# A change to a kernel

A Trainium2 kernel in raw Bass for eight cores. Each change is traced through the code before it is run; then its result is given, and at the end why.

## The inputs

From the reference program:

~~~python
kernel_name = 'mk_vit_tower_cls_d2_tok_img768_r4_a4e19a'
~~~

The reference program's inputs, by name, type and shape, before any split over the cores:

~~~text
x: float32 [16, 3, 128, 128]
cls_tok: float32 [1, 1, 192]
L0_tok_ln1_g: float32 [768]
L0_tok_ln1_b: float32 [768]
L0_tok_W: float32 [768, 192]
L0_tok_b: float32 [192]
L0_tok_ln2_g: float32 [192]
L0_tok_ln2_b: float32 [192]
L0_attn_Wq: float32 [192, 192]
L0_attn_Wk: float32 [192, 192]
L0_attn_Wv: float32 [192, 192]
L0_attn_Wo: float32 [192, 192]
L0_ffn_attn_q: float32 [4, 192, 768]
L0_ffn_attn_k: float32 [4, 192, 768]
L0_ffn_attn_v: float32 [4, 192, 768]
L0_ffn_attn_o: float32 [4, 768, 192]
L0_ffn_ffn_wi: float32 [4, 192, 768]
L0_ffn_ffn_wo: float32 [4, 768, 192]
L0_ffn_ln1: float32 [4, 192]
L0_ffn_ln2: float32 [4, 192]
L0_ffn_ln_f: float32 [192]
L0_ffn_rel_emb: float32 [32, 12]
L0_ffn_gate_w: float32 [2, 192, 8]
L0_ffn_moe_w1: float32 [2, 8, 192, 768]
L0_ffn_moe_w2: float32 [2, 8, 768, 192]
L1_attn_sc_token: float32 [1, 196, 192]
L1_attn_W_qkv: float32 [192, 576]
L1_attn_W_proj: float32 [192, 192]
L1_attn_b_proj: float32 [192]
L1_ffn_w_fc_sh: float32 [192, 192]
L1_ffn_w_proj_sh: float32 [192, 192]
L1_ffn_w1: float32 [8, 192, 192]
L1_ffn_w2: float32 [8, 192, 192]
L1_ffn_router_w: float32 [8, 192]
L1_ffn_balance_bias: float32 [8]
~~~

## The kernel

This version passes the check below. Parts that the changes do not touch are left out, as marked.

~~~python
import numpy as np
import concourse.bass as bass
from concourse import mybir
from contextlib import ExitStack
F32 = mybir.dt.float32
U32 = mybir.dt.uint32
ALU = mybir.AluOpType
ACT = mybir.ActivationFunctionType
AX = mybir.AxisListType
CORES = 8
ALL_IMAGES, SIDE, PATCH, COLORS = 16, 8, 16, 3
IMAGES = ALL_IMAGES // CORES
NP = SIDE * SIDE
N = NP + 1
T = IMAGES * N
D, D0, D1 = 192, 128, 64
PIX = PATCH * PATCH * COLORS
PJ = PIX // 128
HEADS, DH, DK = 12, 16, 64
HP = 32
HG = 128 // HP
NG = HEADS // HG
F, FC = 768, 6
FH = FC // 2
HB = HEADS // 2
LAYERS, E = 4, 8
EPS5, EPS6 = 1e-5, 1e-6
MOE_LAYERS = (1, 3)
SC = 196
SCH = SC // 2
KEYS = SC + N
KT = 3
NBUCKETS, MAX_DISTANCE = 32, 128
BK = 128 // NBUCKETS
BGROUPS = -(-N // BK)
BSPLIT = (0, (BGROUPS + 1) // 2, BGROUPS)
W = PJ * D
RING = 20
WARM_UP = 18
VEC = {}
# ... lines 41 to 46 left out
NVEC = _at
ENTRIES = [("tok", W), ("a_qv", 3 * D * 2), ("a_k", 2 * HP * HEADS), ("a_o", 2 * D)]
# ... lines 49 to 55 left out
LOADS = ["tok", "a_qv", "a_k"]
# ... lines 57 to 65 left out
A_O_PARTS = 5 * HG + HG
PARTS = {"a_qv": 3, "a_o": A_O_PARTS, "b_sc": 3, "b_o": 3, "shared": 8, **{f"pair{_p}": 3 for _p in range(E // 2)}}
OUTS = {name: k for k, name in enumerate(["a", *(f"{_m}{_l}" for _l in range(LAYERS) for _m in "of"), "b", "r"])}
ENTRY = {name: k for k, (name, _) in enumerate(ENTRIES)}
LOAD = {name: k for k, name in enumerate(LOADS)}
ARRIVED = {name: 16 * sum(PARTS.get(LOADS[j], 1) for j in range(k % RING, k + 1, RING)) for name, k in LOAD.items()}
HALVED = {name: k for k, name in enumerate([*(f"f{_l}" for _l in MOE_LAYERS), "r"])}
def bucket_one_hot():
    rel = np.arange(N - 1, -N, -1)
    nb, exact = NBUCKETS // 2, NBUCKETS // 4
    n = np.abs(rel)
    scale = np.float32(np.log(MAX_DISTANCE / exact))
    large = exact + (np.log(np.maximum(n, 1).astype(np.float32) / np.float32(exact)) / scale
                     * np.float32(nb - exact)).astype(np.int32)
    bucket = (rel > 0) * nb + np.where(n < exact, n, np.minimum(large, nb - 1))
    hot = (np.arange(NBUCKETS)[:, None] == bucket[None, :]).astype(np.float32)
    return np.concatenate([np.pad(hot, ((0, 0), (b, 0)))[:, :2 * N - 1] for b in range(BK)], 0)
def constants():
    p = np.arange(128)
    ident = p[:, None] == p[None, :]
    halves = p[:, None] % D1 == p[None, :] % D1
    causal = np.where(np.arange(N)[None, :] >= p[:, None], 1.0, 0.5)
    return np.concatenate([ident, halves, causal], 1).astype(np.float32)
def spreads():
    sel = np.zeros((E, E + E // 2, 128), np.float32)
    for e in range(E):
        sel[e, e] = 1
        sel[e, E + e // 2, e % 2 * D1:e % 2 * D1 + D1] = 1
    return sel.reshape(E, -1)
class Count:
    def __init__(self, sem, per, start=0):
        self.sem, self.per, self.start = sem, per, start
    def at(self, step, n):
        return self.start + step * self.per + n
def wait(eng, c, step, n):
    if c.at(step, n) > 0:
        eng.wait_ge(c.sem, c.at(step, n))
def vit_tower(nc, a, out):
    ctx = ExitStack()
    with ctx:
        def sb(name, shape, dt=F32):
            return ctx.enter_context(nc.sbuf_tensor(name, shape, dt))
        def sem(name):
            return ctx.enter_context(nc.semaphore(name))
        def count(name, per=1, start=0):
            return Count(sem(name), per, start)
# ... lines 112 to 114 left out
        ident, halves, causal = cst[:, 0:128], cst[:, 128:256], cst[0:N, 256:256 + N]
# ... lines 116 to 123 left out
        ln_rstd = sb("ln_rstd", [128, T])
# ... lines 125 to 154 left out
        rq = sb("rq", [N, IMAGES])
# ... lines 156 to 158 left out
        def part(p, *shape):
            n = int(np.prod(shape))
            x = big[0:p, cut[0]:cut[0] + n]
            cut[0] += n
            assert cut[0] <= big.shape[1], cut
            names = "abcd"[:len(shape)]
            return x.rearrange(f"p ({' '.join(names)}) -> p {' '.join(names)}",
                               **dict(zip(names, shape))) if len(shape) > 1 else x
        P = part(N, 2, IMAGES, HB * N)
        PT = part(128, 2, IMAGES, HB * N)
# ... lines 169 to 173 left out
        X = part(128, PIX)
# ... lines 175 to 198 left out
        bank = ctx.enter_context(nc.psum_tensor("bank", [128, 8, 512], F32))
        def vecs(name, k=0, n=1):
            return vec[:, VEC[name][0] + k:VEC[name][0] + k + n]
# ... lines 202 to 269 left out
        b_qkv = sem("b_qkv")
        b_rq = sem("b_rq")
        b_qa, b_qd, b_kd, b_vd = (sem(f"b_{x}") for x in ("qa", "qd", "kd", "vd"))
# ... lines 273 to 287 left out
        def over(x, n):
            return x.unsqueeze(1).broadcast_to([x.shape[0], n, x.shape[1]])
        def chunks(x, n):
            return x[:, 0:n * T].rearrange("p (j t) -> p j t", j=n)
        A_SCORES, A_Y, A_SUMS = (4, 0), (4, 6), (5, 7)
        UNITS = [(h, i) for h in range(2) for i in range(IMAGES)]
        VBANK = ((4, 5), (6, 7))
        V_DONE = ((v_act, 1), (v_act, 2), (v_dve, 1), (v_act, 3))
        BU = HB * IMAGES
        PAIRS = [(0, g, k) for k in range(2) for g in range(NG)] + [(1, g, k) for g in range(NG) for k in range(2)]
        AHEAD = 3
        SPREAD_BANKS = (6, 7, 2, 3)
        HIDDEN = [((p, k), (p + 1, k), (p + k, 2)) for p in range(0, E // 2, 2) for k in range(2)]
        GROUPS = [(i, g) for i in range(IMAGES) for g in range(NG)]
# ... lines 302 to 330 left out
        def undivided(u):
            return PAIRS[u][2] == 0
        def transposed_bank(u):
            return 6 if u < BU - AHEAD else 2 * (u % AHEAD)
        def heads_of(u):
            i, g, k = PAIRS[u]
            return [(g * HG + x, slice(x * HP, (x + 1) * HP)) for x in (k, k + 2)]
        def context(i, g0=0, g1=NG):
            return yT[:, g0:g1, i * N:(i + 1) * N], bank[:, 7, (i * NG + g0) * N:(i * NG + g1) * N].rearrange("p (g n) -> p g n", g=g1 - g0)
        NORMED = ((0, 0, NG), (1, 0, NG - 1), (1, NG - 1, NG))
        R_BANKS = (6, 1, 3)
# ... lines 342 to 348 left out
            def twice(x):
                return x[:, D0:D].unsqueeze(1).broadcast_to([x.shape[0], 2, D1])
            def two(x):
                return x.rearrange("p (r c) -> p r c", r=2)
# ... lines 353 to 409 left out
        NVECS = 32
        DENSE = 3
        def slot(e):
            return 2 * (e // 2 % 2) + e % 2
        def loaded(eng, name):
            k = LOAD[name]
            eng.wait_ge(s_w[k % RING], ARRIVED[name])
            return ring[:, k % RING, :]
        @block.gpsimd
        def _(pool):
# ... lines 420 to 441 left out
            def times_gain(gain, layer):
                for c in range(2):
                    pool.tensor_scalar(ug_next[:, c, :], uT[:, c, :], vecs(gain, 2 * layer + c), None,
                                       ALU.mult).then_inc(n_next.sem, 1)
# ... lines 446 to 455 left out
                def by_head(u, x, op):
                    h, i = UNITS[u]
                    p = P[:, h, i, :].rearrange("p (h k) -> p h k", h=HB)
                    return pool.tensor_tensor(p, p, x[:, i, h * HB:(h + 1) * HB].unsqueeze(2).broadcast_to([N, HB, N]), op)
                def subtracted(u):
                    wait(pool, p_max, layer, u + 1)
                    by_head(u, mx, ALU.add).then_inc(p_sub.sem, 1)
# ... lines 463 to 478 left out
            pool.wait_ge(c_mem, 6)
            pool.memset(v[:, :, 0:2 * HEADS * HP].rearrange("p i (h d) -> p i h d", d=HP)[:, :, :, DH:DH + 1], 1.0).then_inc(c_mem, 1)
            wait(pool, y_0, OUTS[f"f{LAYERS - 1}"], 1)
            pool.memset(bP[:, :, :, KEYS:], 0.0)
            pool.tensor_copy(pick.rearrange("p (x c) -> p x c", x=HG), ident[:, DH::HP].unsqueeze(2).broadcast_to([128, HG, HP])).then_inc(c_mem, 1)
            for k in range(2):
                i, g0, g1 = NORMED[k]
# ... lines 486 to 493 left out
        def _(act):
            act.dma_start(X[:, 0:PIX // 2], a["patches"][:, 0:PIX // 2]).then_inc(s_x[0], 16)
            steps = [0]
            def power_of(dst, src, power, bias, scale, signal):
                steps[0] += 1
                act.activation(dst, src, ACT.Ln, bias=bias, scale=scale).then_inc(a_step, 1)
                act.wait_ge(a_step, steps[0])
                act.activation(dst, dst, ACT.Exp, scale=power).then_inc(signal, 1)
            def inverse_root(dst, src, eps, signal, scale=1.0):
                power_of(dst, src, -0.5, eps[:, :], scale, signal.sem)
            act.wait_ge(c_eps, 3)
            def ready(function):
                act.activation(unused[:, :], eps5[:, :], function)
# ... lines 507 to 511 left out
            for j in range(3):
                act.activation(Xt[:, j, :], bank[:, 0, j * 128:(j + 1) * 128], ACT.Identity,
                               scale=vecs("ln1_g", j), bias=vecs("ln1_b", j)).then_inc(t_xa, 1)
            wait(act, t_var, 1, 1)
            inverse_root(rs[:, :], mv[:, 1:2], eps5, t_rs)
            act.wait_ge(t_yt, 1)
            act.activation(hT[:, 0, :].rearrange("p (i n) -> p i n", n=N)[:, :, 1:N],
                           bank[:, 3, 0:128].rearrange("p (i n) -> p i n", n=NP), ACT.Identity,
                           scale=vecs("ln2_g"), bias=vecs("ln2_b")).then_inc(t_ha, 1)
            for s in range(2):
                act.wait_ge(t_bias, s + 1)
                k0, k1 = BSPLIT[s] * BK, min(N, BSPLIT[s + 1] * BK)
                act.activation(bias[:, :, k0:k1], bank[0:N, s, 0:(k1 - k0) * HEADS].rearrange("p (k h) -> p h k", h=HEADS),
                               ACT.Copy).then_inc(t_bev, 1)
            def column_root(layer, eps, scale=1.0):
                wait(act, n_ms, layer, 2)
                inverse_root(rcol[:, :], bank[0:N, 5, 0:IMAGES], eps[0:N], n_rc, scale=scale)
            def ln_block(k):
                for c in range(2):
                    wait(act, l_xc, k, c + 1)
                    act.activation(sq[:, c, :], xc[:, c, :], ACT.Square).then_inc(l_sq.sem, 1)
                wait(act, l_var, k, 1)
                if k == 1:
                    inverse_root(rstd[:, :], bank[:, 7, 0:T], eps56, n_rs, scale=1.0 + EPS6)
                    column_root(0, eps56, scale=1.0 + EPS6)
                inverse_root(ln_rstd[:, :], bank[:, 7, 0:T], eps5, l_rs)
            def own_blocks(heads, src, signal):
                for h in heads:
                    r = slice(h * HP, (h + 1) * HP)
                    act.activation(qz[r, :, :, h * N:(h + 1) * N],
                                   src[r, 0:NG * T].rearrange("p (g i n) -> p g i n", g=NG, i=IMAGES),
                                   ACT.Copy).then_inc(signal, 1)
            ln_block(0)
            act.wait_ge(c_mem, 1)
            for i in range(IMAGES):
                act.wait_ge(a_s, i + 1)
                act.activation(aP[:, i].rearrange("p g (x q) -> p x g q", x=HG),
                               bank[0:N, A_SCORES[i]:A_SCORES[i] + HG, 0:NG * N].rearrange("p x (g q) -> p x g q", g=NG), ACT.Square,
                               scale=DH ** -0.5, bias=ones[0:N, 0:1]).then_inc(a_sqr, 1)
            for i in range(IMAGES):
                act.wait_ge(a_z, i + 1)
                power_of(aR[:, i, :], bank[:, A_SUMS[i], 0:NG * N], -1.0, 0.0, 1.0, a_r)
            ln_block(1)
            def t5_squares(layer, which):
                for c in range(2):
                    wait(act, n_u, *((layer, 1 + c) if which else (layer - 1, 3 + c)))
                    act.activation(sq[:, c, :], uT[:, c, :], ACT.Square).then_inc(n_sq.sem, 1)
            def t5_norm(layer, which):
                t5_squares(layer, which)
                t5_root(layer, which)
            def t5_root(layer, which):
                wait(act, n_ms, layer, 1 + 2 * which)
                inverse_root(rstd[:, :], bank[:, 6 if which else 7, 0:T], eps6, n_rs)
                if not which and layer < LAYERS:
                    column_root(layer, eps6)
            def exp(layer, u):
                h, i = UNITS[u]
                wait(act, p_sub, layer, u + 1)
                act.activation(P[:, h, i, :], P[:, h, i, :], ACT.Exp).then_inc(p_exp.sem, 1)
            for layer in range(LAYERS):
# ... lines 572 to 575 left out
                for h in range(2):
                    wait(act, q_full, layer, h + 1)
                    act.activation(qT[:, h * FH:(h + 1) * FH, :], chunks(bank[:, h], FH), ACT.Copy).then_inc(q_ev.sem, 1)
                def values(u):
                    h, i = UNITS[u]
                    wait(act, v_full, layer, 2 * i + h + 1)
                    act.activation(v[0:N, i, h * HB * DK:(h + 1) * HB * DK], bank[0:N, VBANK[h][i], 0:HB * DK], ACT.Copy,
                                   scale=rcol[:, i:i + 1]).then_inc(v_act.sem, 1)
                def inverse_sums(u):
                    wait(act, c_full, layer, u + 1)
                    power_of(cR[:, u, :], bank[:, 4 + u, FH * N:2 * FH * N], -1.0, 0.0, 1.0, c_inv.sem)
                wait(act, n_rc, layer, 1)
                for u in range(3):
                    exp(layer, u)
                values(0)
                exp(layer, 3)
                values(1)
                values(3)
                for u in range(4):
                    inverse_sums(u)
                if layer not in MOE_LAYERS:
                    t5_squares(layer, 1)
                    wait(act, f_up, layer, 1)
                    act.activation(hid[:, 0, 0:FH, :], chunks(bank[:, 4], FH), ACT.Relu).then_inc(f_ev0.sem, 1)
                    t5_root(layer, 1)
                else:
# ... lines 602 to 606 left out
                    def spread_weights(k):
                        n = min(3, E - 3 * k)
                        wait(act, g_bc, m, k + 1)
                        act.activation(cwb[:, 3 * k:3 * k + n, :], chunks(bank[:, 6 + k % 2], n), ACT.Copy).then_inc(g_bev.sem, 1)
                    for e in range(E):
                        for s in range(2):
                            wait(act, e_up, m, 2 * e + s + 1)
                            if e == 3:
                                wait(act, f_dn, m, 1)
                            elif e > 3:
                                wait(act, e_dn, m, e - 3)
                            act.activation(hid[:, slot(e), s * FH:(s + 1) * FH, :],
                                           chunks(bank[:, (0, 4)[e % 2] + s], FH), ACT.Gelu).then_inc(e_act.sem, 1)
                        if e != 1 and e < 4:
                            spread_weights(e and e - 1)
                    ready(ACT.Ln)
            t5_norm(LAYERS, 0)
            act.wait_ge(c_mem, 7)
            for g in range(NG):
                act.wait_ge(b_sc, 1)
                for i in range(IMAGES):
                    act.activation(kcat[:, g, i, 0:SC], bank[:, g, 0:SC], ACT.Copy).then_inc(b_sca, 1)
            ln_block(2)
            act.wait_ge(b_qkv, 2)
            own_blocks((0, 2), bank[:, 6], b_qa)
            act.wait_ge(b_qkv, 3)
            act.activation(rq[:, :], bank[0:N, 7, IMAGES * D:IMAGES * D + IMAGES], ACT.Copy, scale=DH ** -0.5).then_inc(b_rq, 1)
            act.wait_ge(b_rq, 1)
            def exps(u):
                i, s = u // HB, 2 * (u % HB)
                act.wait_ge(b_mx, u + 1)
                for k in range(2):
                    last = act.activation(bP[:, i, s + k, 0:KEYS], bank[0:N, 2 * (u % AHEAD) + k, 0:KEYS], ACT.Exp,
                                          scale=rq[:, i:i + 1] if undivided(u) else 1.0, bias=mx[:, i, s + k:s + k + 1])
                last.then_inc(b_ex, 1)
            def inverse(k):
                i, g0, g1 = NORMED[k]
                act.wait_ge(b_sum, k + 1)
                power_of(bR[:, g0:g1, i * N:(i + 1) * N], bank[:, R_BANKS[k], 0:(g1 - g0) * N].rearrange("p (g n) -> p g n", g=g1 - g0), -1.0, 0.0, 1.0, b_inv)
            for u in range(AHEAD):
                exps(u)
            for u in range(0, BU, 2):
                act.wait_ge(b_pt, u + 1)
                act.activation(bPT[:, 0].rearrange("p t n -> p (t n)"), bank[0:SCH, transposed_bank(u), 0:KT * 2 * N],
                               ACT.Copy).then_inc(b_pa, 1)
                for k in (u + AHEAD, u + AHEAD + 1):
                    if k < BU:
                        exps(k)
                if u == BU - 4:
                    inverse(0)
            inverse(1)
            inverse(2)
            for c in range(2):
                wait(act, l_xc, 3, c + 1)
                act.activation(sq[:, c, :], xc[:, c, :], ACT.Square).then_inc(l_sq.sem, 1)
            act.wait_ge(r_log, 1)
            power_of(rcol[:, :], bank[0:N, 5, 2 * IMAGES * E:2 * IMAGES * E + IMAGES], -0.5, eps5[0:N], 1.0, r_col)
            act.wait_ge(r_col, 1)
            for i in range(IMAGES):
                act.activation(lg[:, i, :], bank[0:N, 5, i * E:(i + 1) * E], ACT.Exp, scale=rcol[:, i:i + 1]).then_inc(r_exp, 1)
            wait(act, l_var, 3, 1)
            power_of(rstd[:, :], bank[:, 7, 0:T], -1.0, eps5[:, :], 1.0, r_rs)
            for p in range(E // 2 + 1):
                act.wait_ge(r_up, p + 1)
                n = 3 if p else 2
                act.activation(r2[:, p, 0:n, :], chunks(bank[:, p], n), ACT.Relu).then_inc(r_rel, 1)
                act.wait_ge(r_rel, p + 1)
                act.activation(r2[:, p, 0:n, :], r2[:, p, 0:n, :], ACT.Square).then_inc(r_sqr, 1)
        @block.vector
        def _(dve):
            steps = [0]
            def step(ins):
                steps[0] += 1
                ins.then_inc(v_step, 1)
                dve.wait_ge(v_step, steps[0])
# ... lines 682 to 710 left out
            def divided(layer):
                wait(dve, n_rs, layer, 2)
                wait(dve, n_ug, layer, 4)
                for c in range(2):
                    dve.tensor_tensor(xn[:, c, :], ug[:, c, :], rstd[:, :], ALU.mult).then_inc(g_xn.sem, 1)
            def ln_block(k, meanwhile=None):
                wait(dve, l_mean, k, 1)
                for c in range(2):
                    dve.tensor_tensor(xc[:, c, :], hT[:, c, :], bank[:, 6, 0:T], ALU.subtract).then_inc(l_xc.sem, 1)
                if meanwhile:
                    meanwhile()
                if k == 1:
                    wait(dve, l_xc, k, 2)
                    for c in range(2):
                        dve.tensor_scalar(ug[:, c, :], xc[:, c, :], vecs("t5_ln1", c), None, ALU.mult).then_inc(n_ug.sem, 1)
                wait(dve, l_rs, k, 1)
                dve.tensor_tensor(uT[:, :, :], xc[:, :, :], over(ln_rstd[:, :], 2), ALU.mult).then_inc(l_done.sem, 1)
            def copy_halves(name, b):
                wait(dve, y_half, HALVED[name], 1)
                dve.tensor_copy(half_y[:, :], bank[:, b + 1, 0:T]).then_inc(y_copy.sem, 1)
# ... lines 731 to 733 left out
            dve.wait_ge(a_k, 1)
            dve.tensor_tensor(k3, chunks(bank[:, 1], NG), over(ln_rstd[:, :], NG), ALU.mult).then_inc(a_kd, 1)
            dve.wait_ge(a_q, 1)
            dve.tensor_tensor(q3.rearrange("p (g t) -> p g t", g=NG), chunks(bank[:, 0], NG), over(ln_rstd[:, :], NG),
                              ALU.mult).then_inc(a_qr, 1)
            dve.wait_ge(a_v, 1)
            dve.wait_ge(c_mem, 3)
            dve.tensor_copy(vp[:, :, :, 0:DH], bank[0:N, 2, 0:IMAGES * D].rearrange("p (i h d) -> p i h d", i=IMAGES, h=HEADS)
                            ).then_inc(a_vd, 1)
            for i in range(IMAGES):
# ... lines 744 to 762 left out
                def add():
                    dve.tensor_tensor(uT[:, c, :], uT[:, c, :], src, ALU.add).then_inc(n_u.sem, 1)
# ... lines 765 to 774 left out
            def biased(layer, u):
                h, i = UNITS[u]
                wait(dve, s_full, layer, u + 1)
                dve.scalar_tensor_tensor(P[:, h, i, :], bank[0:N, u, 0:HB * N], rcol[:, i:i + 1],
                                         bias[:, h * HB:(h + 1) * HB, :].rearrange("p h k -> p (h k)"),
                                         ALU.mult, ALU.add).then_inc(p_add.sem, 1)
            def largest(layer, u):
                h, i = UNITS[u]
                wait(dve, p_add, layer, u + 1)
                dve.tensor_reduce(mx[:, i, h * HB:(h + 1) * HB], P[:, h, i, :].rearrange("p (h k) -> p h k", h=HB), AX.X, ALU.max,
                                  negate=True).then_inc(p_max.sem, 1)
            def best_two(src, found=None):
                for i in range(IMAGES):
                    last = dve.max(top[:, i, :], src[:, i, :])
                step(last)
                if found:
                    found()
                for i in range(IMAGES):
                    last = dve.max_index(idx[:, i, :], top[:, i, :], src[:, i, :])
                step(last)
                step(dve.tensor_copy(idf[:, :, :], idx[:, :, :]))
            def one_hot(i, place, then, op, dst):
                if place:
                    return dve.tensor_scalar(dst[:, i, :], iot[:, i, :], idf[:, i, 1:2], then, ALU.is_equal, op)
                return dve.scalar_tensor_tensor(dst[:, i, :], iot[:, i, :], idf[:, i, 0:1], then, ALU.is_equal, op)
            dve.wait_ge(t_bev, 2)
            for layer in range(LAYERS):
# ... lines 802 to 809 left out
                def transposed(u):
                    h, i = UNITS[u]
                    wait(dve, pt_full, layer, u + 1)
                    dve.tensor_copy(PT[0:N, h, i, :], bank[0:N, u, 0:HB * N]).then_inc(pt_ev.sem, 1)
                def contexts(u):
                    h, i = UNITS[u]
                    wait(dve, c_inv, layer, u + 1)
                    dve.tensor_tensor(cT[:, h * FH:(h + 1) * FH, i * N:(i + 1) * N],
                                      bank[:, 4 + u, 0:FH * N].rearrange("p (j n) -> p j n", j=FH),
                                      cR[:, u, :].rearrange("p (j n) -> p j n", j=FH), ALU.mult).then_inc(c_ev.sem, 1)
                for u in range(4):
                    biased(layer, u)
                    largest(layer, u)
                transposed(0)
                transposed(1)
# ... lines 825 to 882 left out
            def shared_values():
                dve.wait_ge(b_sc, 2)
                dve.tensor_copy(vsp[:, :, :, 0:DH], bank[0:SCH, 5, 0:2 * D].rearrange("p (j h d) -> p j h d", j=2, h=HEADS)
                                ).then_inc(b_scd, 1)
            ln_block(2, shared_values)
            dve.wait_ge(b_qkv, 1)
            def by_token(r):
                x = ln_rstd[r, :].rearrange("p (i n) -> p i n", i=IMAGES).unsqueeze(1)
                return x.broadcast_to([x.shape[0], NG, IMAGES, N])
            dve.tensor_tensor(kcat[:, :, :, SC:KEYS], bank[:, 4, 0:NG * T].rearrange("p (g i n) -> p g i n", g=NG, i=IMAGES),
                              by_token(slice(0, 128)), ALU.mult).then_inc(b_kd, 1)
            dve.wait_ge(b_qkv, 2)
            for h in (1, 3):
                r = slice(h * HP, (h + 1) * HP)
                dve.scalar_tensor_tensor(qz[r, :, :, h * N:(h + 1) * N],
                                         bank[r, 6, 0:NG * T].rearrange("p (g i n) -> p g i n", g=NG, i=IMAGES), DH ** -0.5,
                                         by_token(slice(h * HP, (h + 1) * HP)), ALU.mult, ALU.mult).then_inc(b_qd, 1)
            def largest(u):
                i, s = u // HB, 2 * (u % HB)
                dve.wait_ge(b_s, u + 1)
                b0 = 2 * (u % AHEAD)
                m = mx[:, i, s:s + 2]
                last = dve.tensor_reduce(m, bank[0:N, b0:b0 + 2, 0:KEYS], AX.X, ALU.max, negate=True)
                if undivided(u):
                    step(last)
                    dve.wait_ge(b_rq, 1)
                    last = dve.tensor_scalar(m, m, rq[:, i:i + 1], None, ALU.mult)
                last.then_inc(b_mx, 1)
            def raw(k):
                dve.wait_ge(b_y, (HB, 2 * HB - 2)[k])
                dve.tensor_copy(*context(*NORMED[k])).then_inc(b_raw, 1)
            largest(0)
            dve.wait_ge(b_qkv, 3)
            dve.tensor_copy(vp[:, :, :, 0:DH], bank[0:N, 7, 0:IMAGES * D].rearrange("p (i h d) -> p i h d", i=IMAGES, h=HEADS)
                            ).then_inc(b_vd, 1)
            for u in range(1, AHEAD):
                largest(u)
            for u in range(BU):
                if u + AHEAD < BU:
                    largest(u + AHEAD)
                if u % 2:
                    if u == BU - 1:
                        raw(1)
                    dve.wait_ge(b_pt, u + 1)
                    dve.tensor_copy(bPT[:, 1].rearrange("p t n -> p (t n)"), bank[0:SCH, transposed_bank(u), 0:KT * 2 * N]).then_inc(b_pd, 1)
                if u == HB:
                    raw(0)
            i, g0, g1 = NORMED[2]
            dve.wait_ge(b_y, BU)
            dve.wait_ge(b_inv, 3)
            y, x = context(i, g0, g1)
            dve.tensor_tensor(y, x, bR[:, g0:g1, i * N:(i + 1) * N], ALU.mult).then_inc(b_end, 1)
            for c in range(2):
                wait(dve, (y_0, y_1)[c], OUTS["b"], 1)
                dve.scalar_tensor_tensor(hT[:, c, :], bank[:, c, 0:T], vecs("b_proj", c), hT[:, c, :],
                                         ALU.add, ALU.add).then_inc(b_res, 1)
            dve.wait_ge(b_res, 2)
            wait(dve, l_mean, 3, 1)
            for c in range(2):
                dve.tensor_tensor(xc[:, c, :], hT[:, c, :], bank[:, 6, 0:T], ALU.subtract).then_inc(l_xc.sem, 1)
            dve.wait_ge(r_exp, IMAGES)
            step(dve.tensor_scalar(lg[:, :, :], lg[:, :, :], 1.0, None, ALU.add))
            step(dve.reciprocal(lg[:, :, :], lg[:, :, :]))
            step(dve.tensor_tensor(cw, lg[:, :, :], over(vecs("balance", 0, E)[0:N], IMAGES), ALU.add))
# ... lines 947 to 970 left out
        def _(pe):
            def mm(dst, lhs, rhs, start, stop):
                return pe.matmul(dst, lhs, rhs, start=start, stop=stop)
            def both_chunks(dst, w0, w1, x, start=True, stop=True):
                mm(dst, w0, x[:, 0, :], start, False)
                return mm(dst, w1, x[0:D1, 1, :], False, stop)
            def chunk1(b, terms, start=True, stop=True, at=0):
                for j, (w, x) in enumerate(terms):
                    half = (at + j) % 2
                    r = slice(half * D1, (half + 1) * D1)
                    last = mm(bank[r, b + 1, 0:T], w[:, D0:D], x, start and j < 2, stop and j >= len(terms) - 2)
                return last
            def chunk0(b, terms, start=True, stop=True):
                for j, (w, x) in enumerate(terms):
                    last = mm(bank[:, b, 0:T], w[:, 0:D0], x, start and j == 0, stop and j == len(terms) - 1)
                return last
            def add_halves(name, b):
                wait(pe, y_copy, HALVED[name], 1)
                mm(bank[:, b + 1, 0:T], halves, half_y[:, :], True, True).then_inc(y_1.sem, 1)
            def whole(b, w, x, at, n):
                for j in range(at, at + n):
                    last = mm(bank[:, b, 0:T], w[:, j * 128:(j + 1) * 128], x[:, j, :], j == 0, j == FC - 1)
                return last
            def back(name, b, w, x, n):
                for c, y in enumerate((y_0, y_1)):
                    for k in range(n):
                        at = (2 * k + c) * D0
                        last = mm(bank[:, b + c, 0:T], w[:, at:at + D0], x[:, k, :], k == 0, k == n - 1)
                    last.then_inc(y.sem, 1)
            def blocks(w, x, n):
                return [(w[:, j * D:(j + 1) * D], x[:, j, :]) for j in range(n)]
            def moments(b, x):
                mm(bank[:, b, 0:T], mean_of[:, :], x[:, 0, :], True, False)
                return mm(bank[:, b, 0:T], mean_half[:, :], x[:, 1, :], False, True)
            def column_moments(layer):
                for i in range(IMAGES):
                    n, dst = slice(i * N, (i + 1) * N), bank[0:N, 5, i:i + 1]
                    mm(dst, sq[:, 0, n], mean_of[:, 0:1], True, False)
                    last = mm(dst, sq[:, 1, n], mean_half[:, 0:1], False, True)
                last.then_inc(n_ms.sem, 1)
            def keep_warm(n, b):
                for k in range(n):
                    mm(bank[:, b, 0:128], mean_of[:, :], mean_of[:, :], True, True)
            pe.wait_ge(c_mean, 2)
            keep_warm(WARM_UP, 7)
            pe.wait_ge(s_vec, NVECS)
            for s in range(2):
                pe.wait_ge(t_xn, s + 1)
                for c in range(3):
                    j = 3 * s + c
                    last = pe.transpose(bank[:, s, c * 128:(c + 1) * 128], Xn[:, j * 128:(j + 1) * 128], ident)
                last.then_inc(t_tr, 1)
            w = loaded(pe, "tok")
            mm(bank[:, 2, 0:D], ident, vecs("tok_b", 0, D), True, False)
            for j in range(PJ):
                if j < 3:
# ... lines 1027 to 1032 left out
            for s in range(2):
# ... lines 1034 to 1037 left out
                last.then_inc(t_bias, 1)
            keep_warm(4, 5)
            pe.wait_ge(t_yn, 2)
            for c in range(2):
                last = pe.transpose(bank[:, 3 + c, 0:128], yn[:, c * 128:(c + 1) * 128], ident)
            last.then_inc(t_yt, 1)
            keep_warm(3, 5)
            def ln_mean(k):
                moments(6, hT).then_inc(l_mean.sem, 1)
            def ln_var(k):
                wait(pe, l_sq, k, 2)
                moments(7, sq).then_inc(l_var.sem, 1)
            pe.wait_ge(c_cls, 2)
            pe.wait_ge(t_ha, 1)
            pe.wait_ge(t_hd, 1)
            ln_mean(0)
            keep_warm(3, 5)
            def keys_and_queries(bk, wk, bq, wq, x, norm, signals):
                n = HEADS * HP
                for g in range(NG):
                    mm(bank[:, bk, g * T:(g + 1) * T], wk[:, g * 128:(g + 1) * 128], x[:, 0, :], g == 0, False)
                ln_var(norm)
                for g in range(NG):
                    mm(bank[:, bq, g * T:(g + 1) * T], wq[:, g * 128:(g + 1) * 128], x[:, 0, :], g == 0, False)
                for g in range(NG):
                    at, end = slice(n + g * 128, n + (g + 1) * 128), g == NG - 1
                    last_k = mm(bank[:, bk, g * T:(g + 1) * T], wk[0:D1, at], x[0:D1, 1, :], False, end)
                    last_q = mm(bank[:, bq, g * T:(g + 1) * T], wq[D1:128, at], x[D1:128, 1, :], False, end)
                last_k.then_inc(signals[0], 1)
                last_q.then_inc(signals[1], 1)
            def values(b, w):
                for i in range(IMAGES):
                    dst, n = bank[0:N, b, i * D:(i + 1) * D], slice(i * N, (i + 1) * N)
                    mm(dst, uT[:, 0, n], w[:, 0:D], True, False)
                    last = mm(dst, uT[:, 1, n], w[:, D:2 * D], False, True)
                return last
            w, wk = loaded(pe, "a_qv"), loaded(pe, "a_k")
            wait(pe, l_xc, 0, 2)
            pe.wait_ge(t_bev, 2)
            keys_and_queries(1, wk, 0, w, xc, 0, (a_k, a_q))
            wait(pe, l_done, 0, 1)
            values(2, w[:, 2 * HEADS * HP:]).then_inc(a_v, 1)
            pe.wait_ge(a_qr, 1)
            pe.wait_ge(a_kd, 1)
            for i in range(IMAGES):
                if i:
                    pe.wait_ge(a_vd, 1)
                for g in range(NG):
                    for x in range(HG):
                        r = slice(x * HP, (x + 1) * HP)
# ... lines 1088 to 1090 left out
            pe.wait_ge(a_sqr, 1)
            keep_warm(4, 7)
            for i in range(IMAGES):
                pe.wait_ge(a_p, i + 1)
# ... lines 1095 to 1101 left out
                last.then_inc(a_y, 1)
                keep_warm(3 - i, (7, 3)[i])
            w = loaded(pe, "a_o")
            keep_warm(4, 3)
            pe.wait_ge(a_yd, IMAGES)
            back("a", 0, w, ayT, NG)
            keep_warm(3, 3)
            pe.wait_ge(a_res, 2)
            ln_mean(1)
            keep_warm(5, 3)
            def project0(w, x, b, s, among=None):
                for j in range(FH):
                    if among and j == 1:
                        among()
                    k = s * FH + j
                    mm(bank[:, b, j * T:(j + 1) * T], w[:, k * 128:(k + 1) * 128], x[:, 0, :], j == 0, False)
            def project1_both(w, x, b, signal):
                for j in range(FH):
                    for s in range(2):
                        r = slice(s * D1, (s + 1) * D1)
                        last = mm(bank[:, b + s, j * T:(j + 1) * T], w[r, F + j * 128:F + (j + 1) * 128], x[r, 1, :],
                                  False, j == FH - 1)
                        if j == FH - 1:
                            last.then_inc(signal.sem, 1)
            def squares(layer, which):
                if layer or which:
                    wait(pe, n_sq, layer, 2 * which + 2)
                    moments(6 if which else 7, sq).then_inc(n_ms.sem, 1)
                else:
                    ln_var(1)
            def transposed(layer, u):
                h, i = UNITS[u]
                wait(pe, p_exp, layer, u + 1)
                for k in range(HB):
                    last = pe.transpose(bank[0:N, u, k * N:(k + 1) * N], P[:, h, i, k * N:(k + 1) * N], ident[0:N, 0:N])
                last.then_inc(pt_full.sem, 1)
            def contexts(layer, u):
# ... lines 1139 to 1151 left out
            def scores(layer, h, part):
                if part:
                    wait(pe, s_part, layer, 2 * h + 2)
                for j in range(FH):
                    for i in range(IMAGES):
                        k, n = (part + i) % 2, slice(i * N, (i + 1) * N)
                        r, x = slice(k * DK, (k + 1) * DK), 2 * j + k
                        last = mm(bank[0:N, 2 * h + i, x * N:(x + 1) * N], qT[r, h * FH + j, n], kT[r, h * FH + j, n], True, True)
                        if j == FH - 1:
                            last.then_inc((s_full if part else s_part).sem, 1)
            for layer in range(LAYERS):
# ... lines 1163 to 1177 left out
                def values0(h, i):
                    mm(bank[0:N, VBANK[h][i], 0:F // 2], ug[:, 0, i * N:(i + 1) * N], wv[:, h * F // 2:(h + 1) * F // 2],
                       True, False)
                def values1(i):
                    for h in range(2):
                        r = slice(h * D1, (h + 1) * D1)
                        mm(bank[0:N, VBANK[h][i], 0:F // 2], ug[r, 1, i * N:(i + 1) * N], wv[r, F:F + F // 2],
                           False, True).then_inc(v_full.sem, 1)
# ... lines 1186 to 1209 left out
                def both_ev(n):
                    wait(pe, c_ev, layer, n)
# ... lines 1212 to 1237 left out
                def gates():
                    wait(pe, g_xn, m, 2)
                    for i in range(IMAGES):
                        n = slice(i * N, (i + 1) * N)
                        g = vecs("gate", m * 2 * E, 2 * E)
                        mm(bank[0:N, 6, i * E:(i + 1) * E], xn[:, 0, n], g[:, 0:E], True, False)
                        last = mm(bank[0:N, 6, i * E:(i + 1) * E], xn[:, 1, n], g[:, E:2 * E], False, True)
                    last.then_inc(g_log.sem, 1)
# ... lines 1246 to 1259 left out
                def two_down(g):
                    pair = [(e, blocks(loaded(pe, f"w2_{layer}_{e}"), hid[:, slot(e)], FC), e == E - 1)
                            for e in (2 * g, 2 * g + 1)]
                    for e, terms, end in pair:
                        wait(pe, e_muld, m, e + 1)
                        wait(pe, e_mulp, m, e + 1)
                        last = chunk1(2, terms, start=False, stop=end)
                        if end:
                            last.then_inc(y_half.sem, 1)
                    for e, terms, end in pair:
                        last = chunk0(2, terms, start=False, stop=end)
                        last.then_inc((y_0 if end else e_dn).sem, 1)
                two_up(0)
                wait(pe, g_cw, m, 1)
                for i in range(IMAGES):
                    last = pe.transpose(bank[:, 6, 256 + i * N:256 + (i + 1) * N], cw_wide[:, i, :], ident[0:N, 0:N])
                last.then_inc(g_cwt.sem, 1)
                wait(pe, f_ev0, layer, 1)
# ... lines 1278 to 1284 left out
                def spread(k):
                    if k == 2:
                        wait(pe, g_bev, m, 1)
                    n = min(3, E - 3 * k)
                    for j in range(n):
                        e = 3 * k + j
                        last = mm(bank[:, 6 + k % 2, j * T:(j + 1) * T], sel[:, e * 128:(e + 1) * 128], cwT[:, :], True, True)
                    last.then_inc(g_bc.sem, 1)
# ... lines 1293 to 1304 left out
            wk = loaded(pe, "b_k")
            sc, wv = w[:, 0:2 * SC], w[:, 2 * SC:]
            n = HEADS * HP
            for g in range(NG):
                mm(bank[:, g, 0:SC], wk[:, g * 128:(g + 1) * 128], sc[:, 0:SC], True, False)
            for g in range(NG):
                r = slice(g % 2 * D1, (g % 2 + 1) * D1)
                last = mm(bank[:, g, 0:SC], wk[r, n + g * 128:n + (g + 1) * 128], sc[r, SC:2 * SC], False, True)
            last.then_inc(b_sc, 1)
            def shared_values(j):
                dst, s = bank[0:SCH, 5, j * D:(j + 1) * D], slice(j * SCH, (j + 1) * SCH)
                mm(dst, sc[:, 0:SC][:, s], wv[:, 0:D], True, False)
                return mm(dst, sc[:, SC:2 * SC][:, s], wv[:, D:2 * D], False, True)
            shared_values(0)
            pe.wait_ge(f_res, 2)
            ln_mean(2)
            shared_values(1).then_inc(b_sc, 1)
            wait(pe, l_xc, 2, 2)
            keys_and_queries(4, wk, 6, loaded(pe, "b_q"), xc, 2, (b_qkv, b_qkv))
            wait(pe, l_done, 2, 1)
            for i in range(IMAGES):
                mm(bank[0:N, 7, IMAGES * D + i:IMAGES * D + i + 1], ln_rstd[:, i * N:(i + 1) * N], ident[:, 0:1], True, True)
            values(7, wv).then_inc(b_qkv, 1)
            def b_scores(u):
                i, g, k = PAIRS[u]
                if u >= AHEAD:
                    pe.wait_ge(b_ex, u - AHEAD + 1)
                for j in range(2):
                    r, x = slice(j * D1, (j + 1) * D1), k + 2 * j
                    last = mm(bank[0:N, 2 * (u % AHEAD) + j, 0:KEYS], qz[r, g, i, x * N:(x + 1) * N], kcat[r, g, i, :], True, True)
                last.then_inc(b_s, 1)
            def rows_evicted(u):
                pe.wait_ge((b_pa, b_pd)[u % 2], u // 2 + 1)
            def b_transposed(u):
                i, s = u // HB, 2 * (u % HB)
                if 0 < u < BU - AHEAD:
                    rows_evicted(u - 1)
                pe.wait_ge(b_ex, u + 1)
                for t in range(KT):
                    for x in range(2):
                        k = (2 * t + x) * N
                        last = pe.transpose(bank[0:SCH, transposed_bank(u), k:k + N], bP[:, i, s + x, t * SCH:(t + 1) * SCH], ident[0:N, 0:N])
                last.then_inc(b_pt, 1)
            def probabilities(u, t):
                rows = SCH if t < 2 else N
                return rows, [(h, r, bPT[0:rows, u % 2, t, j * N:(j + 1) * N]) for j, (h, r) in enumerate(heads_of(u))]
            def b_sums(u):
                rows_evicted(u)
                for t in range(KT):
                    rows, terms = probabilities(u, t)
                    for h, r, p in terms:
                        last = mm(bank[r, R_BANKS[2], 0:N], ones[0:rows, 0:HP], p, t == 0, t == KT - 1)
                return last
            def b_values(u):
                i, g, _ = PAIRS[u]
                rows_evicted(u)
                if u == HB:
                    pe.wait_ge(b_raw, 1)
                at = (i * NG + g) * N
                for t in range(KT):
                    rows, terms = probabilities(u, t)
                    for h, r, p in terms:
                        last = mm(bank[r, 7, at:at + N], vsp[:, t, h, :] if t < 2 else vz[0:N, i, h, :], p, t == 0, t == KT - 1)
                last.then_inc(b_y, 1)
            def b_totals(k):
                i, g0, g1 = NORMED[k]
                pe.wait_ge(b_raw, k + 1)
                mm(bank[:, R_BANKS[k], 0:(g1 - g0) * N], pick, context(i, g0, g1)[0], True, True).then_inc(b_sum, 1)
            pe.wait_ge(b_sca, NG * IMAGES)
            pe.wait_ge(b_scd, 1)
            pe.wait_ge(c_mem, 8)
            pe.wait_ge(b_kd, 1)
            pe.wait_ge(b_qa, 2)
            for u in range(AHEAD):
                b_scores(u)
            for u in range(BU + 1):
                if u + AHEAD < BU:
                    if u == 0:
                        pe.wait_ge(b_qd, 2)
                    b_scores(u + AHEAD)
                if u == 1:
                    pe.wait_ge(b_vd, 1)
                if u < BU:
                    b_transposed(u)
                if u == BU - 1:
                    b_totals(1)
                if u >= BU - 1:
                    last = b_sums(u - 1)
                    if u == BU:
                        last.then_inc(b_sum, 1)
                if u >= 1:
                    b_values(u - 1)
                if u == BU - AHEAD:
                    b_totals(0)
            w = loaded(pe, "b_o")
            pe.wait_ge(b_nrm, 2)
            y = (y_0, y_1)
            for k in range(NG):
                if k == NG - 1:
                    pe.wait_ge(b_end, 1)
                for c in range(2):
                    at = (2 * k + c) * D0
                    last = mm(bank[:, c, 0:T], w[:, at:at + D0], yT[:, k, :], k == 0, k == NG - 1)
                    if k == NG - 1:
                        last.then_inc(y[c].sem, 1)
            keep_warm(3, 4)
            pe.wait_ge(b_res, 2)
            ln_mean(3)
            keep_warm(4, 4)
            wait(pe, l_xc, 3, 2)
            w = loaded(pe, "shared")
            for k in range(2):
                for j in range(2):
                    last = mm(bank[:, 0, j * T:(j + 1) * T], w[:, (2 * k + j) * D0:(2 * k + j + 1) * D0], xc[:, k, :],
                              k == 0 and j == 0, k == 1 and j == 1)
            last.then_inc(r_up, 1)
            pe.wait_ge(c_cls, 5)
# ... lines 1422 to 1451 left out
            for i in range(IMAGES):
                last = pe.transpose(bank[:, 5, 256 + i * N:256 + (i + 1) * N], cw_wide[:, i, :], ident[0:N, 0:N])
            last.then_inc(r_cwt, 1)
            pe.wait_ge(r_cws, 1)
            for j in range(3):
                for q, of in enumerate(HIDDEN):
                    if q >= 2 and j == 0:
                        pe.wait_ge(r_rel, q + 1)
                    p, part = of[j]
# ... lines 1461 to 1478 left out
def _chunked(x):
    return np.concatenate([x[:D0], np.concatenate([x[D0:], x[D0:]], 0)], 1)
def _padded(x):
    y = np.zeros((x.shape[0], HEADS, HP), x.dtype)
    y[:, :, :DH] = x.reshape(x.shape[0], HEADS, DH)
    return y.reshape(x.shape[0], HEADS * HP)
def _up(x):
    return np.concatenate([x[:D0], np.concatenate([x[D0:, :F // 2], x[D0:, F // 2:]], 0)], 1)
def _down(x):
    return x.reshape(-1, 128, x.shape[1]).transpose(1, 0, 2).reshape(128, -1)
def _diagonal(x, n):
    r, c = x.shape
    y = np.zeros((n, r, n, c), x.dtype)
    for k in range(n):
        y[k, :, k, :] = x
    return y.reshape(n * r, n * c)
def kernel(**inputs):
# ... lines 1496 to 1542 left out
    a = {n: nc.dram_tensor(f"in_{n}", v.shape, F32, kind="ExternalInput").ap() for n, v in arrays.items()}
    a["patches"] = nc.dram_tensor("in_patches", patches.shape[1:], F32, kind="ExternalInput").ap()
    out = nc.dram_tensor("out_T", (D, T), F32, kind="ExternalOutput").ap()
# ... lines 1546 to 1551 left out
~~~

## The check

Each version is built for the chip and then run in the instruction-level simulator with its race detector on. The run must end, and the outputs must be finite and agree with the reference within bounds. A version can fail by a data race, a semaphore race, a deadlock, NaN or inf, wrong values, a read of memory that it has not written, or a refusal by the build. The simulator fills memory that was never written with NaN and refuses most reads of bytes that still belong to an earlier tile.

## Change 1, to the kernel above

~~~diff
--- before.py
+++ after.py
@@ -630,7 +630,7 @@
             act.wait_ge(b_qkv, 2)
             own_blocks((0, 2), bank[:, 6], b_qa)
             act.wait_ge(b_qkv, 3)
-            act.activation(rq[:, :], bank[0:N, 7, IMAGES * D:IMAGES * D + IMAGES], ACT.Copy, scale=DH ** -0.5).then_inc(b_rq, 1)
+            act.activation(rq[:, :], bank[0:N, 3, 0:IMAGES], ACT.Copy, scale=DH ** -0.5).then_inc(b_rq, 1)
             act.wait_ge(b_rq, 1)
             def exps(u):
                 i, s = u // HB, 2 * (u % HB)
@@ -643,17 +643,16 @@
                 i, g0, g1 = NORMED[k]
                 act.wait_ge(b_sum, k + 1)
                 power_of(bR[:, g0:g1, i * N:(i + 1) * N], bank[:, R_BANKS[k], 0:(g1 - g0) * N].rearrange("p (g n) -> p g n", g=g1 - g0), -1.0, 0.0, 1.0, b_inv)
-            for u in range(AHEAD):
-                exps(u)
+            exps(0)
             for u in range(0, BU, 2):
+                exps(u + 1)
+                if u == BU - 2:
+                    inverse(0)
                 act.wait_ge(b_pt, u + 1)
                 act.activation(bPT[:, 0].rearrange("p t n -> p (t n)"), bank[0:SCH, transposed_bank(u), 0:KT * 2 * N],
                                ACT.Copy).then_inc(b_pa, 1)
-                for k in (u + AHEAD, u + AHEAD + 1):
-                    if k < BU:
-                        exps(k)
-                if u == BU - 4:
-                    inverse(0)
+                if u + 2 < BU:
+                    exps(u + 2)
             inverse(1)
             inverse(2)
             for c in range(2):
@@ -911,20 +910,21 @@
             def raw(k):
                 dve.wait_ge(b_y, (HB, 2 * HB - 2)[k])
                 dve.tensor_copy(*context(*NORMED[k])).then_inc(b_raw, 1)
-            largest(0)
-            dve.wait_ge(b_qkv, 3)
+            for u in range(AHEAD):
+                largest(u)
+            dve.wait_ge(b_qkv, 4)
             dve.tensor_copy(vp[:, :, :, 0:DH], bank[0:N, 7, 0:IMAGES * D].rearrange("p (i h d) -> p i h d", i=IMAGES, h=HEADS)
                             ).then_inc(b_vd, 1)
-            for u in range(1, AHEAD):
-                largest(u)
             for u in range(BU):
-                if u + AHEAD < BU:
+                if u + AHEAD < BU and not u % 2:
                     largest(u + AHEAD)
                 if u % 2:
                     if u == BU - 1:
                         raw(1)
                     dve.wait_ge(b_pt, u + 1)
                     dve.tensor_copy(bPT[:, 1].rearrange("p t n -> p (t n)"), bank[0:SCH, transposed_bank(u), 0:KT * 2 * N]).then_inc(b_pd, 1)
+                    if u + AHEAD < BU:
+                        largest(u + AHEAD)
                 if u == HB:
                     raw(0)
             i, g0, g1 = NORMED[2]
@@ -1065,8 +1065,8 @@
                     last_q = mm(bank[:, bq, g * T:(g + 1) * T], wq[D1:128, at], x[D1:128, 1, :], False, end)
                 last_k.then_inc(signals[0], 1)
                 last_q.then_inc(signals[1], 1)
-            def values(b, w):
-                for i in range(IMAGES):
+            def values(b, w, images=range(IMAGES)):
+                for i in images:
                     dst, n = bank[0:N, b, i * D:(i + 1) * D], slice(i * N, (i + 1) * N)
                     mm(dst, uT[:, 0, n], w[:, 0:D], True, False)
                     last = mm(dst, uT[:, 1, n], w[:, D:2 * D], False, True)
@@ -1323,8 +1323,9 @@
             keys_and_queries(4, wk, 6, loaded(pe, "b_q"), xc, 2, (b_qkv, b_qkv))
             wait(pe, l_done, 2, 1)
             for i in range(IMAGES):
-                mm(bank[0:N, 7, IMAGES * D + i:IMAGES * D + i + 1], ln_rstd[:, i * N:(i + 1) * N], ident[:, 0:1], True, True)
-            values(7, wv).then_inc(b_qkv, 1)
+                last = mm(bank[0:N, 3, i:i + 1], ln_rstd[:, i * N:(i + 1) * N], ident[:, 0:1], True, True)
+            last.then_inc(b_qkv, 1)
+            values(7, wv, (0,))
             def b_scores(u):
                 i, g, k = PAIRS[u]
                 if u >= AHEAD:
@@ -1376,15 +1377,19 @@
             pe.wait_ge(b_kd, 1)
             pe.wait_ge(b_qa, 2)
             for u in range(AHEAD):
+                if u == 1:
+                    pe.wait_ge(b_rq, 1)
                 b_scores(u)
+            values(7, wv, (1,)).then_inc(b_qkv, 1)
+            pe.wait_ge(b_qd, 2)
+            keep_warm(2, 6)
+            b_transposed(0)
             for u in range(BU + 1):
                 if u + AHEAD < BU:
-                    if u == 0:
-                        pe.wait_ge(b_qd, 2)
                     b_scores(u + AHEAD)
                 if u == 1:
                     pe.wait_ge(b_vd, 1)
-                if u < BU:
+                if 0 < u < BU:
                     b_transposed(u)
                 if u == BU - 1:
                     b_totals(1)
~~~

### Trace

**Step 1. Hunks in order.** Sizes: N=65, IMAGES=2, NG=3, HB=6, BU=12, AHEAD=3, KEYS=261, SCH=98.
- ACT: the `rq` source moves from bank 7 to bank 3, columns 0:2.
- ACT: `exps` is re-interleaved with the `bPT[:, 0]` copies, and `inverse(0)` moves to u=10.
- DVE: `largest(0..2)` all precede the `vp` copy. That copy waits for `b_qkv` 4. For odd u, `largest(u+3)` follows the `bPT[:, 1]` copy.
- PE: `values` takes an image list.
- PE: the `rq` matmuls go to bank 3 and increment `b_qkv`. Image 0 values go to bank 7 with no increment.
- PE: there is a `b_rq` wait before `b_scores(1)`. Image 1 values follow `b_scores(2)`, then come the `b_qd` wait, `keep_warm(2, 6)` and `b_transposed(0)`. The loop skips transposition 0.

**Step 2. `b_qkv` counts.** PE increments in order: last key, last query, last `rq` matmul, last image 1 value matmul, giving 1, 2, 3, 4. All come from PE, whose matmuls complete in program order by the Trainium skill's TensorE page. The ACT wait of 3 therefore means bank 3 is filled. The DVE wait of 4 means both images are in bank 7, because image 0 was issued earlier. The printed waits of 1 and 2 keep their meaning.

**Step 3. Bank 3.** Does anything else still use bank 3 when the `rq` matmul writes it? The last MoE result is in banks 2 and 3, and PE passed `pe.wait_ge(f_res, 2)` before `ln_mean(2)`. The body that increments `f_res` is left out, but the following `b_k` matmuls write banks 0 to 2 even before that wait, and the `rq` write sits after it. Shared keys occupy banks 0 to 2 and shared values bank 5. `ln_rstd` is complete: DVE waits for `l_rs` before `l_done`, and PE waits for `l_done`. The second image's start flag clears bits, not data, so column 0 survives.
Who overwrites bank 3 next? `b_scores(1)`, banks 2 and 3. `if u == 1: pe.wait_ge(b_rq, 1)` precedes it, and `b_rq` comes from the ACT read itself. `b_scores(0)` uses banks 0 and 1 only. Is there a cycle? ACT reads after `b_qa` and `b_qkv` 3, and neither needs `b_scores(1)`. Closed.

**Step 4. Bank 7.** `ln_var(2)` left its moments there. ACT read them before `l_rs`, which PE knows through `l_done`. Image 0 fills 0:192 and image 1 fills 192:384. Image 1 starts with a flag that clears the bank's bits, but image 0's two-matmul group has ended and its data stays. ACT no longer reads bank 7, and DVE reads it only after count 4. `b_values(0)`, the next writer, is in trip 1 behind `pe.wait_ge(b_vd, 1)`. `uT` and `wv` live longer by three score groups. No printed write to `uT` falls in between. The ring slot refill code is left out; the printed `loaded` calls after this point are `b_o` and `shared`, with the pair loads beyond, fewer than 20 entries.

**Step 5. Bank 6 and the early transposition.** Queries in bank 6 are read by ACT for blocks 0 and 2 and by DVE for 1 and 3. PE passes `b_qa` 2 before the scores and `b_qd` 2 before `keep_warm(2, 6)`. The warm matmuls and transposes are both PE work in order. `b_transposed(0)` needs `b_ex` 1, from `exps(0)`, which needs `b_mx` 1, from `largest(0)`, which needs `b_s` 1 and `b_rq`. None needs trip 0. `b_scores(3)`, which reads blocks 1 and 3 (PAIRS[3]=(0,0,1)), still comes after `b_qd`. Scores 0 to 2 have k=0, so blocks 0 and 2 suffice.

**Step 6. First trips for deadlock.** ACT: exps 0, exps 1, wait `b_pt` 1, copy 0, exps 2, exps 3, wait `b_pt` 3, copy 2, exps 4. DVE: largest 0, 1, 2, `vp`, largest 3 (`b_s` 4), wait `b_pt` 2, copy 1, largest 4 (`b_s` 5), largest 5 (`b_s` 6).
PE trip 0: score 3 waits `b_ex` 1, met. Trip 1: score 4 waits `b_ex` 2, met; `b_vd` needs count 4, already issued; transposition 1 waits `b_pa` 1, which ACT gives after `b_pt` 1. Trip 2: score 5 waits `b_ex` 3, from exps 2 after copy 0; transposition 2 waits `b_pd` 1, which follows `b_pt` 2. Trip 3: score 6 waits `b_ex` 4, from exps 3, whose `b_mx` 4 is DVE's u=0 work. All advance.

**Step 7. Middle trips.** Trip 6: score 9 waits `b_ex` 7; exps 6 follows copy 4 and needs `b_mx` 7, from `largest(6)` in DVE's u=3 after `b_pt` 4. Transposition 6 waits `b_pd` 3. `b_values(5)` then makes `b_y` 6. DVE at u=6 does `largest(9)` (`b_s` 10, trip 6) and then `raw(0)` with `b_y` 6. Trip 7's `b_values(6)` waits `b_raw` 1, met. Its score 10 needs `b_ex` 8; exps 7 needs `b_mx` 8, from DVE's u=4.

**Step 8. Last trips.** Trip 8: score 11 waits `b_ex` 9, exps 8 after copy 6, with `b_mx` 9 from u=5. Trip 9: `b_ex` 10 comes from exps 9, before ACT's `b_pt` 9 wait; `b_mx` 10 is u=6. `b_values(8)` passes `b_pa` 5, then `b_totals(0)` writes bank 6, whose last reader was copy 8. Trip 10: `b_ex` 11, exps 10 after copy 8. `b_values(9)` gives `b_y` 10. ACT u=10: exps 11 needs `b_mx` 12, from DVE's u=8; `inverse(0)` needs `b_sum` 1, given in trip 9; then `b_pt` 11. Trip 11: `b_ex` 12 met, `b_totals(1)` waits `b_raw` 2, which DVE gives after `b_y` 10 and before its `b_pt` 12 wait. `b_sums(10)` waits `b_pa` 6. Trip 12 waits `b_pd` 6. No cycle.

**Step 9. Reuse and coverage.** Are all units handled once? ACT: 0, then odd 1..11 and even 2..10. DVE: 0 to 2, then 3 to 11 for u=0..8. Increments stay in unit order, so `b_ex` and `b_mx` counts match units. Does copy 2 overwrite `bPT[:, 0]` before `b_values(0)` reads it? Copy 2 waits `b_pt` 3; transposition 2 is after `b_values(0)` in PE order. For odd slots, transposition 3 follows `b_values(1)`. The late banks 0, 2, 4 for transpositions 9 to 11 are covered by `b_ex` 10, 11, 12, and `bP` and `mx` slices are distinct per unit. ACT and DVE reads of one score bank remain chained by `b_mx`; the bank 6 copies alternate behind `rows_evicted`.

**Step 10. Late `inverse(0)`.** `power_of` keeps its own step count, and `b_inv` is still raised in order 0, 1, 2. The pool's body for it is partly left out; the printed consumers, `b_nrm` 2 and `b_inv` 3, are after the loop. Bank 6 is next written by `ln_mean(3)`, behind `b_res`, hence behind `b_inv` 3.

**Step 11. Forecast.** No fault follows from the printed lines. The riskiest access is the `rq` read from bank 3, a score bank; `pe.wait_ge(b_rq, 1)` before `b_scores(1)` closes it. The second risk, image 1 values late in bank 7, closes with `b_qkv` 4 and `b_vd`. The version is expected to pass.

Verdict before the run: it passes the check (chance of passing: 91 in 100).

### Result

The version passed the check. It also gave the right result on a Trainium2 chip.

## Why change 1 passed

A near version failed with a data race:

~~~text
PsumBankConflict: PSUM bank conflict (core 0): Activation READ(bank) and the earlier PE WRITE(bank) both use PSUM bank 7, partitions 0-31, and nothing orders them: the earlier instruction is PE instruction #1235 and engine Activation is only synchronized with PE instructions through #1233.
Prior Instruction I-2971 :  PE Matmult out=[dt.float32@bank_set+3584:[[4096, 65], [1, 192]]] in=[dt.float32@ring_set+7496:[[23040, 128], [1, 192]], dt.float32@uT_set+130:[[260, 128], [1, 65]]] start_tensor_calc=False stop_tensor_calc=True tile_size=(128, 128) tile_position=(0, 0) 
[cut]
~~~

From that version to this one:

~~~diff
--- before.py
+++ after.py
@@ -631,5 +631,5 @@
             own_blocks((0, 2), bank[:, 6], b_qa)
             act.wait_ge(b_qkv, 3)
-            act.activation(rq[:, :], bank[0:N, 7, IMAGES * D:IMAGES * D + IMAGES], ACT.Copy, scale=DH ** -0.5).then_inc(b_rq, 1)
+            act.activation(rq[:, :], bank[0:N, 3, 0:IMAGES], ACT.Copy, scale=DH ** -0.5).then_inc(b_rq, 1)
             act.wait_ge(b_rq, 1)
             def exps(u):
@@ -1324,5 +1324,5 @@
             wait(pe, l_done, 2, 1)
             for i in range(IMAGES):
-                last = mm(bank[0:N, 7, IMAGES * D + i:IMAGES * D + i + 1], ln_rstd[:, i * N:(i + 1) * N], ident[:, 0:1], True, True)
+                last = mm(bank[0:N, 3, i:i + 1], ln_rstd[:, i * N:(i + 1) * N], ident[:, 0:1], True, True)
             last.then_inc(b_qkv, 1)
             values(7, wv, (0,))
@@ -1378,4 +1378,6 @@
             pe.wait_ge(b_qa, 2)
             for u in range(AHEAD):
+                if u == 1:
+                    pe.wait_ge(b_rq, 1)
                 b_scores(u)
             values(7, wv, (1,)).then_inc(b_qkv, 1)
~~~

The change splits the work on bank 7. ACT's `rq` read now waits only for `b_qkv` 3, which the last `rq` matmul raises, while `values(7, wv, (0,))` follows that increment and is not covered by it.

In the near version `rq` still lay in bank 7. The message shows ACT's bank 7 read against a PE matmul with output `[1, 192]` and rhs from `ring_set`. Its lhs at `uT_set+130` fits the second chunk (offset 2·65) of image 0, so it is the closing matmul of `values(7, wv, (0,))`. PE instruction #1235 is two after #1233, the last one ACT had synchronised with, which fits the two value matmuls after `last.then_inc(b_qkv, 1)`.

Here the `rq` matmuls, which turn row 0 of `ln_rstd` into a column through `ident[:, 0:1]`, write `bank[0:N, 3, i:i + 1]`, and ACT reads `bank[0:N, 3, 0:IMAGES]`, so the value matmuls touch another bank. Bank 3 is next written by `b_scores(1)` (banks 2 and 3), and `if u == 1: pe.wait_ge(b_rq, 1)` holds that until ACT's read is done. The rule is the PSUM skill page's: two engines must not use one bank × quadrant at once, even in different columns; the message applies it per bank and partitions.

The trace in hindsight. The forecast was right. Steps 2 to 4 decide it: bank 3 is filled before `b_qkv` 3 and guarded by `b_rq`, and "ACT no longer reads bank 7", which is the exact conflict of the near version. Step 4 did not spell out that image 0's matmuls run unordered beside the `rq` read. Recounted, the `b_qkv` totals 1 to 4, the `b_ex` and `b_mx` counts per trip and the last trips agree with the code. Step 3 rested partly on the left-out body behind `f_res`, step 4 on left-out ring refill code and step 10 on a partly left-out Pool body; the pass settles these doubts for the simulator, and the chip run gave the right result.

To carry over. When an increment is moved ahead of later matmuls on the same PSUM bank, check every reader that waits for it against those matmuls, by bank and not by column; if the read moves to another bank, check that bank's next writer waits for the read.
